# A change to a kernel

A Trainium2 kernel in raw Bass. Each change is traced through the code before it is run; then its result is given, and at the end why.

## The inputs

The reference program's inputs, by name, type and shape:

~~~text
L0_attn_x: float32 [16, 256, 256]
L0_attn_w_q: float32 [256, 256]
L0_attn_b_q: float32 [256]
L0_attn_w_k: float32 [256, 256]
L0_attn_b_k: float32 [256]
L0_attn_w_v: float32 [256, 256]
L0_attn_b_v: float32 [256]
L0_attn_w_g: float32 [256, 256]
L0_attn_b_g: float32 [256]
L0_attn_w_o: float32 [256, 256]
L0_attn_b_o: float32 [256]
L0_attn_gn_weight: float32 [256]
L0_attn_gn_bias: float32 [256]
L0_ffn_router_w: float32 [8, 256]
L0_ffn_gate_up_proj: float32 [8, 256, 1024]
L0_ffn_down_proj: float32 [8, 512, 256]
L0_ffn_shared_gate_w: float32 [256, 512]
L0_ffn_shared_up_w: float32 [256, 512]
L0_ffn_shared_down_w: float32 [512, 256]
~~~

## The kernel

This version passes the check below. Parts that the changes do not touch are left out, as marked.

~~~python
from contextlib import ExitStack
import numpy as np
import concourse.bass as bass
from concourse import mybir
F32 = mybir.dt.float32
F32R = mybir.dt.float32r
I32 = mybir.dt.int32
ALU = mybir.AluOpType
ACT = mybir.ActivationFunctionType
X = mybir.AxisListType.X
P = 128
SEQS, SEQ, D = 16, 256, 256
HEADS = 8
HD = D // HEADS
HALF = HD // 2
PAIRS = SEQS // 2
TOK = 2 * SEQ
TILES = TOK // P
NTILE = SEQS * SEQ // P
KT = D // P
EXPERTS, FF = 8, 512
FT = FF // P
SLOTS = NTILE + EXPERTS - 1
TOKENS = SEQS * SEQ
RING = 4
# ... lines 26 to 31 left out
def build(nc, x, w_q, b_q, w_k, b_k, w_v, b_v, w_g, b_g, w_o, b_o, gn_w, gn_b, router_w,
          gate_up, down, sh_gate, sh_up, sh_down, rotation, squares, token_seats, free_seats, out):
    ctx = ExitStack()
    with ctx:
        def scratch(name, shape, dt=F32):
            return nc.dram_tensor(name, shape, dt, kind="Internal").ap()
        def f32(ap):
            return ap.bitcast(F32)
# ... lines 40 to 45 stand in the diff
        ident = sb("ident", [P, P])
        causal = sb("causal", [P, P])
        before = sb("before", [P, P])
# ... lines 49 to 51 left out
        minus_half = sb("minus_half", [P, TILES * HEADS])
# ... lines 53 to 55 left out
        norm_w = sb("norm_w", [P, D])
        norm_b = sb("norm_b", [P, D])
# ... lines 58 to 71 left out
        powed = sb("powed", [P, TILES])
        powed1 = sb("powed1", [P, TILES])
        zero = sb("zero", [P, EXPERTS])
        region = sb("region", [P, EXPERTS])
        seat = sb("seat", [P, RING, SEAT], I32)
        dest = sb("dest", [P, RING], I32)
        places = ExitStack()
        with places:
            p_sb = tensors(places)
            retT = p_sb("retT", [P, 2, TOK])
            y = p_sb("y", [P, TILES, D])
            yT = p_sb("yT", [P, 2, KT, TOK], F32R)
            x_res = p_sb("x_res", [P, TILES, D])
            x1T = p_sb("x1T", [P, 2, KT, TOK], F32R)
            x1 = p_sb("x1", [P, TILES, D])
# ... lines 87 to 99 left out
        sb = tensors(ctx)
        w_dn = sb("w_dn", [P, EXPERTS, FT, D])
        w_gu = sb("w_gu", [P, EXPERTS, KT, 2 * FF])
        w_gu_hi = sb("w_gu_hi", [P, EXPERTS, KT, 2 * FF], F32R)
        first = ExitStack()
        with first:
# ... lines 106 to 116 left out
            with ExitStack() as shared:
# ... lines 118 to 121 left out
                gate = s_sb("gate", [P, TILES, D])
            s_sb = sb
            xz = s_sb("xz", [P, RING, 2 * D])
# ... lines 125 to 148 left out
            zs = sb("zs", [P, TILES, D])
            var = sb("var", [P, TILES * HEADS])
            var_e = sb("var_e", [P, TILES * HEADS])
            rstd = sb("rstd", [P, TILES * HEADS])
            stats = sb("stats", [P, TILES, 6])
            mv = sb("mv", [P, TILES, 2])
            ln_e = sb("ln_e", [P, TILES])
            ln_r = sb("ln_r", [P, TILES])
            lgT = sb("lgT", [EXPERTS, TOK])
        duo = [ctx.enter_context(nc.psum_tensor(f"duo{i}", [P, 2, 512], F32)) for i in range(4)]
        sim_duo = (duo[1], duo[3], duo[0])
        def new(name):
            return ctx.enter_context(nc.semaphore(name))
        class sig:
            apart = new("apart")
# ... lines 164 to 186 left out
            gate_ok = new("gate_ok")
# ... lines 188 to 190 left out
            av_ps = new("av_ps")
# ... lines 192 to 196 left out
            rstd_ok = new("rstd_ok")
            rn_ok = new("rn_ok")
            y_w = new("y_w")
            y_b = new("y_b")
            y_ok = new("y_ok")
# ... lines 202 to 211 left out
            x1_ok = new("x1_ok")
            x1_out = new("x1_out")
            x1T_ps = new("x1T_ps")
# ... lines 215 to 220 left out
            h_lo = new("h_lo")
# ... lines 222 to 225 left out
            dn_ps = new("dn_ps")
            zs_ok = new("zs_ok")
            zs_out = new("zs_out")
            zero_ok = new("zero_ok")
            zrow_out = new("zrow_out")
# ... lines 231 to 242 left out
            egu_in = [new(f"egu_in{e}") for e in range(EXPERTS)]
            edn_in = new("edn_in")
            ew_hi = new("ew_hi")
            ew_lo = new("ew_lo")
            ew_lo2 = new("ew_lo2")
            xsT_ps = new("xsT_ps")
# ... lines 249 to 253 left out
            dest_ok = new("dest_ok")
# ... lines 255 to 260 left out
            lne2_ok = new("lne2_ok")
            lnr2_ok = new("lnr2_ok")
# ... lines 263 to 268 stand in the diff
        def apart(eng):
# ... lines 270 to 275 stand in the diff
            for t in range(3):
                step(t)
            with eng.Fori(3, PAIRS - 1) as t:
                step(t)
            for t in range(PAIRS - 1, PAIRS + 2):
# ... lines 281 to 291 left out
        def tile_rows(dram, t, q):
            v = dram.rearrange("(t q p) d -> t p q d", q=q, p=P)
            return v[t] if isinstance(t, int) else v[bass.ds(t, 1)].rearrange("a p q d -> (a p) q d")
# ... lines 295 to 300 left out
        def over(ap, n):
            return bass.AP(ap.tensor, ap.offset, [list(ap.ap[0]), [0, n], *[list(a) for a in ap.ap[1:]]])
# ... lines 303 to 306 left out
        def _(sp):
# ... lines 308 to 324 left out
            sp.dma_start(norm_w[:, :], spread(gn_w)).then_inc(sig.c_in, 16)
            sp.dma_start(norm_b[:, :], spread(gn_b)).then_inc(sig.c_in, 16)
            sp.dma_start(seat_d, free_seats).then_inc(sig.free_out, 16)
            def down_in(first_, after):
                for e in range(first_, after):
                    sp.dma_start(w_dn[:, e, :, :], down[e].rearrange("(k p) n -> p k n", p=P))\
                        .then_inc(sig.edn_in, 16)
            def step(t):
                if has(t + 1):
                    sp.wait_ge(sig.xT_ps, at(t + 1))
                    sp.dma_start(x_in[:, :, :], tile_rows(x, t + 1, TILES)).then_inc(sig.xin, 16)
                if has(t - 1):
                    sp.wait_ge(sig.x1_ok, at(TILES * (t - 1)))
# ... lines 338 to 344 stand in the diff
                        sp.dma_start(w_gu[:, e, :, :], gate_up[e].rearrange("(k p) n -> p k n", p=P))\
                            .then_inc(sig.egu_in[e], 16)
# ... lines 347 to 353 stand in the diff
                    for side in range(2):
                        sp.wait_ge(sig.split_hi, at(4 * t + 2 * side + 2))
                        apart(sp)
                        sp.wait_ge(sig.split_lo, at(4 * t + 2 * side + 2))
                        apart(sp)
                        sp.wait_ge(sig.stack_in, at(192 * t))
                        for part, places in enumerate((slice(1, 3), slice(0, 4, 3))):
                            sp.dma_start(rot_d[side, part].rearrange("e p n -> p e n"), prod[:, side, places, :])\
                                .then_inc(sig.rot_out[side], 16)
                    for side in range(2):
                        sp.wait_ge(sig.rot_out[side], at(32 * (t + 1)))
                        apart(sp)
                        sp.wait_ge(sig.s_ps, at(8 * t))
                        for group, part in enumerate(((0, 1, 0), (0, 0, 1))[side]):
                            for e in range(2):
                                lo = HD * group + HALF * e
# ... lines 370 to 381 stand in the diff
                    apart(sp)
                    row = sp.value_load(slot_ri[0:1, one(s)], min_val=0, max_val=SEATS - P)
# ... lines 384 to 396 stand in the diff
        @block.scalar
        def _(act):
# ... lines 399 to 423 left out
            def step(t):
# ... lines 425 to 454 left out
                if isinstance(t, int) and t == PAIRS + 1:
                    act.wait_ge(sig.o_ps, 2 * PAIRS)
# ... lines 457 to 459 left out
                if has(t - 2):
# ... lines 461 to 463 left out
                    nc.scalar.activation(lgT[:, :], duo[2][0:EXPERTS, 0, :], ACT.Copy).then_inc(sig.lgT_ok, 1)
                    for j in range(FT):
                        act.wait_ge(sig.gu_ps, at(2 * FT * p + 2 * j + 1))
                        act.wait_ge(sig.h_ok, at(FT * p + j - 1))
                        nc.scalar.activation(s_act[:, j % 2, :], duo[j % 2][:, 0, :], ACT.Silu)\
                            .then_inc(sig.sact_ok, 1)
# ... lines 470 to 479 stand in the diff
                        act.wait_ge(sig.yT_ps, at(p + 1))
                        act.wait_ge(sig.o_ps, at(2 * p))
                        nc.scalar.activation(yT[:, 0, k, :], duo[3][:, k, :], ACT.Copy)\
                            .then_inc(sig.yT_hi, 1)
# ... lines 484 to 497 stand in the diff
            def later_weights_hi():
                act.wait_ge(sig.raw_in, 16 * 5)
                nc.scalar.activation(wo[:, 0, :, :], raw_o[:, :, :], ACT.Copy).then_inc(sig.w_hi, 1)
                nc.scalar.activation(wsgu[:, :, 0, :, :], raw_gu[:, :, :, :], ACT.Copy).then_inc(sig.w_hi, 1)
                nc.scalar.activation(wsd[:, 0, :, :], raw_d[:, :, :], ACT.Copy).then_inc(sig.w_hi, 1)
                act.wait_ge(sig.wrT_ps, 1)
                nc.scalar.activation(wr[:, 0, :, :], duo[2][:, 0, 0:KT * EXPERTS].rearrange("p (k e) -> p k e", k=KT),
                                     ACT.Copy).then_inc(sig.w_hi, 1)
            def split_hi(t, side):
                for e in range(2):
                    act.wait_ge(sig.turned_ok, at(4 * t + 2 * side + e + 1))
                    nc.scalar.activation(prod[:, side, 1 + e, :].bitcast(F32R), prod[:, side, 3 * e, :], ACT.Copy)\
                        .then_inc(sig.split_hi, 1)
            def h_hi(p, j):
                act.wait_ge(sig.h_ok, at(FT * p + j + 1))
                act.wait_ge(sig.dn_ps, at(2 * p))
                nc.scalar.activation(hT[:, 0, j, :], h[:, j % 2, :], ACT.Copy)\
                    .then_inc(sig.h_hi, 1)
            pipeline(act, step)
            act.wait_ge(sig.gu_ps, 2 * FT * PAIRS)
# ... lines 518 to 524 stand in the diff
                    act.wait_ge(sig.eg_ps, at(2 * s))
                    nc.scalar.activation(xsT[:, 0, :, :], duo[3][:, 0, 0:D].rearrange("p (k n) -> p k n", k=KT),
                                         ACT.Copy).then_inc(sig.xsT_hi, 1)
            def slot_step(s, r, u):
                if is_slot(s):
                    act.wait_ge(sig.eg_ps, at(2 * s + 1))
                    act.wait_ge(sig.eh_ok, at(s))
                    nc.scalar.activation(e_act[:, :], duo[r % 2][:, 0, :], ACT.Silu, scale=f32(seat[:, r, :])[:, 2:3])\
# ... lines 533 to 542 left out
        def _(pool):
            nc.gpsimd.memset(minus_half[:, :], -0.5).then_inc(sig.zero_ok, 1)
            nc.gpsimd.memset(minus_one[:, :], -1.0).then_inc(sig.zero_ok, 1)
            nc.gpsimd.memset(inv_e[:, :], float(np.exp(-1.0))).then_inc(sig.zero_ok, 1)
            nc.gpsimd.memset(y[0:1, 0:2, :], 0.0).then_inc(sig.zero_ok, 1)
# ... lines 548 to 553 stand in the diff
                    for side in range(2):
                        pool.wait_ge(sig.prod_ok, at(4 * t + 2 * side + 2))
                        nc.gpsimd.tensor_tensor(prod[:, side, 0, :], prod[:, side, 0, :], prod[:, side, 1, :],
                                                ALU.subtract).then_inc(sig.turned_ok, 1)
                        nc.gpsimd.tensor_tensor(prod[:, side, 3, :], prod[:, side, 3, :], prod[:, side, 2, :],
                                                ALU.add).then_inc(sig.turned_ok, 1)
                if has(t - 1):
                    p = t - 1
                    pool.wait_ge(sig.var_ok, at(2 * p + 2))
                    apart(pool)
# ... lines 564 to 579 stand in the diff
                if isinstance(t, int) and t == PAIRS + 1:
                    expert_rest(3)
# ... lines 582 to 584 left out
                if has(t - 1):
                    p = t - 1
                    pool.wait_ge(sig.mv_ok, at(TILES * (p + 1)))
                    apart(pool)
                    nc.gpsimd.tensor_scalar(ln_e[:, :], mv[:, :, 1], EPS, None, ALU.add).then_inc(sig.lne_ok, 1)
                    pool.wait_ge(sig.lne_ok, at(p + 1))
                    pool.wait_ge(sig.x1_ok, at(TILES * p))
# ... lines 592 to 599 left out
            def take_seats(p):
# ... lines 601 to 608 left out
                nc.gpsimd.tensor_scalar(powed1[:, :], powed[:, :], 1.0, None, ALU.add).then_inc(sig.pow1_ok, 1)
# ... lines 610 to 613 left out
                apart(pool)
                pool.wait_ge(sig.score_ok, at(p + 1))
                apart(pool)
                pool.wait_ge(sig.place_ok, at(p + 1))
                apart(pool)
                for q in range(TILES):
# ... lines 620 to 629 stand in the diff
                    apart(pool)
                    pool.wait_ge(sig.seat_in[r], at(16 * (u + 1)))
                    apart(pool)
                    pool.indirect_dma_start(xz[:, r, :], None, xz_d,
                                            bass.IndirectOffsetOnAxis(ap=seat[:, r, 0:1], axis=0))\
                        .then_inc(sig.xz_in[r], 16)
                    pool.wait_ge(sig.out_done[r], at(16 * u))
                    apart(pool)
                    nc.gpsimd.tensor_copy(dest[:, r:r + 1], seat[:, r, 1:2]).then_inc(sig.dest_ok, 1)
            def slot_step(s, r, u):
                gather(s + 2, *ahead(r, u, 2))
                if is_slot(s - 1):
# ... lines 642 to 644 left out
                    nc.gpsimd.tensor_scalar(ln2_e[:, :], mv2[:, 1:2], EPS, None, ALU.add).then_inc(sig.lne2_ok, 1)
# ... lines 646 to 649 left out
                if is_slot(s - 1):
                    pool.wait_ge(sig.of_ok, at(s))
                    apart(pool)
                    pool.wait_ge(sig.dest_ok, at(s))
                    apart(pool)
                    if is_slot(s - 2):
                        c, turn = ahead(r, u, -2)
                        pool.wait_ge(sig.out_done[c], at(16 * (turn + 1)))
# ... lines 658 to 665 stand in the diff
            def x_lo(t):
                for k in range(KT):
                    dve.wait_ge(sig.xT_hi, at(2 * t + k + 1))
                    dve.wait_ge(sig.vg_ps, at(TILES * t))
                    nc.vector.tensor_tensor(xT[:, 1, k, :], duo[3][:, k, :], f32(xT[:, 0, k, :]), ALU.subtract)\
# ... lines 671 to 687 left out
            nc.vector.scalar_tensor_tensor(out=b_heads, in0=each(mean_b[:, :], HD), scalar=-1.0 / HD,
                                           in1=b_heads, op0=ALU.mult, op1=ALU.add).then_inc(sig.center, 1)
# ... lines 690 to 692 left out
            def step(t):
                if has(t - 1):
                    p = t - 1
                    for j in range(8):
                        dve.wait_ge(sig.s_off, at(8 * p + j + 1))
                        dve.wait_ge(sig.av_ps, at(4 * p + j // 2 - 1))
                        src = sim_duo[j % 3][:, :, :].rearrange("p h (b q) -> p h b q", q=P)[:, :, 0::3, :]
                        mask = bass.AP(causal[:, :].tensor, 0, [[P, P], [0, 2], [0, 2], [1, P]])
                        nc.vector.tensor_tensor(sims[:, j % 4, :, 0::2, :], src, mask, ALU.mult)\
# ... lines 702 to 710 stand in the diff
                        side, e = s // 2, s % 2
                        dve.wait_ge(sig.qk_ps, at(4 * t + s + 1))
                        dve.wait_ge(sig.rot_out[side], at(32 * t))
                        for f in range(2):
                            place_ = (0, 2)[f] if e == 0 else (3, 1)[f]
                            last = nc.vector.scalar_tensor_tensor(
# ... lines 717 to 720 left out
                        last.then_inc(sig.prod_ok, 1)
# ... lines 722 to 738 left out
                if has(t):
# ... lines 740 to 742 left out
                    for q in range(TILES):
                        dve.wait_ge(sig.vg_ps, at(TILES * t + q + 1))
                        dve.wait_ge(sig.av_ps, at(4 * t))
                        dve.wait_ge(sig.gate_ok, at(TILES * t))
                        nc.vector.tensor_tensor(vg[:, q, :], duo[q // 2][:, q % 2, :], bias_vg[:, :], ALU.add)\
# ... lines 748 to 750 left out
                if isinstance(t, int) and t == 0:
                    later_weights_lo()
# ... lines 753 to 767 stand in the diff
                        dve.wait_ge(sig.gu_ps, at(2 * FT * p + 2 * j + 2))
                        dve.wait_ge(sig.sact_ok, at(FT * p + j + 1))
                        dve.wait_ge(sig.h_hi, at(FT * p + j - 1))
                        dve.wait_ge(sig.h_lo, at(FT * p + j - 1))
                        nc.vector.tensor_tensor(h[:, j % 2, :], duo[j % 2][:, 1, :], s_act[:, j % 2, :], ALU.mult)\
                            .then_inc(sig.h_ok, 1)
                        if j:
                            h_lo(p, j - 1)
                        if j == 1:
# ... lines 777 to 785 stand in the diff
                        dve.wait_ge(sig.yT_hi, at(KT * p + k + 1))
                        nc.vector.tensor_tensor(yT[:, 1, k, :], duo[3][:, k, :], f32(yT[:, 0, k, :]), ALU.subtract)\
                            .then_inc(sig.yT_lo, 1)
# ... lines 789 to 815 stand in the diff
                    dve.wait_ge(sig.xb_ok, at(p + 1))
                    nc.vector.tensor_tensor(
                        x_res[:, 2 * i:2 * i + 2, :], duo[0][:, i, :].rearrange("p (q n) -> p q n", q=2),
                        x_res[:, 2 * i:2 * i + 2, :], ALU.add)\
                        .then_inc(sig.z_ok, 1)
            def statistics(p):
                for q in range(TILES):
                    dve.wait_ge(sig.z_ok, at(2 * p + q // 2 + 1))
                    nc.vector.bn_stats(stats[:, q, :], x_res[:, q, :]).then_inc(sig.st_ok, 1)
                for q in range(TILES):
                    dve.wait_ge(sig.st_ok, at(TILES * p + q + 1))
                    apart(dve)
                    dve.wait_ge(sig.lne_ok, at(p))
                    apart(dve)
                    nc.vector.bn_aggr(mv[:, q, :], stats[:, q, :]).then_inc(sig.mv_ok, 1)
# ... lines 831 to 840 stand in the diff
                for n, (lo_, raw_, hi_) in enumerate((
                        (wo[:, 1, :, :], raw_o[:, :, :], wo[:, 0, :, :]),
# ... lines 843 to 847 left out
                    nc.vector.tensor_tensor(lo_, raw_, f32(hi_), ALU.subtract).then_inc(sig.w_lo, 1)
            def split_lo(t, side):
                for e in range(2):
                    dve.wait_ge(sig.split_hi, at(4 * t + 2 * side + e + 1))
                    nc.vector.tensor_tensor(prod[:, side, 3 * e, :], prod[:, side, 3 * e, :], prod[:, side, 1 + e, :],
                                            ALU.subtract).then_inc(sig.split_lo, 1)
            def h_lo(p, j):
                dve.wait_ge(sig.h_hi, at(FT * p + j + 1))
                nc.vector.tensor_tensor(hT[:, 1, j, :], h[:, j % 2, :], f32(hT[:, 0, j, :]), ALU.subtract)\
                    .then_inc(sig.h_lo, 1)
# ... lines 858 to 907 left out
            def find_seats(p):
# ... lines 909 to 916 left out
                nc.vector.tensor_tensor(spot[:, :, :], ranks, start[:, 0:TILES, :], ALU.add).then_inc(sig.route, 1)
                dve.wait_ge(sig.route, at(ROUTE * p + 11))
                dve.wait_ge(sig.hot_ok, at(p + 1))
                nc.vector.tensor_tensor(spot[:, :, :], spot[:, :, :], hot[:, :, :], ALU.mult).then_inc(sig.route, 1)
                dve.wait_ge(sig.route, at(ROUTE * p + 12))
                nc.vector.tensor_reduce(place[:, :], spot[:, :, :], X, ALU.add).then_inc(sig.route, 1)
                dve.wait_ge(sig.route, at(ROUTE * p + 13))
# ... lines 924 to 931 stand in the diff
                    nc.vector.tensor_tensor(xsT[:, 1, :, :], duo[3][:, 0, 0:D].rearrange("p (k n) -> p k n", k=KT),
                                            f32(xsT[:, 0, :, :]), ALU.subtract).then_inc(sig.xsT_lo, 1)
            def slot_step(s, r, u):
                if is_slot(s):
# ... lines 936 to 938 left out
                    nc.vector.scalar_tensor_tensor(out=eh[:, :], in0=duo[r % 2][:, 1, :], scalar=f32(seat[:, r, :])[:, 2:3],
                                                   in1=e_act[:, :], op0=ALU.mult, op1=ALU.mult).then_inc(sig.eh_ok, 1)
# ... lines 941 to 960 left out
        def _(pe):
            mm = nc.tensor.matmul
            def three(out_, left, right, kt, start=True, stop=True):
                for k in range(kt):
                    for n, (a, b) in enumerate(PASSES):
                        last = mm(out_, left(a, k), right(b, k), start=start and k == 0 and n == 0,
                                  stop=stop and k == kt - 1 and n == len(PASSES) - 1)
                return last
            def x_transposes(t):
# ... lines 970 to 972 left out
                for k in range(KT):
                    for q in range(TILES):
                        last = nc.tensor.transpose(duo[3][:, k, q * P:(q + 1) * P], x_in[:, q, k * P:(k + 1) * P], ident[:, :])
# ... lines 976 to 979 left out
            def similarities(p, j):
# ... lines 981 to 992 left out
                for i in range(2):
                    head = 2 * hp + i
                    for kb in range(2):
                        lo = SEQ * b + P * kb
                        last = mm(sim_duo[j % 3][:, i, SEQ * kb:SEQ * (kb + 1)], stack[1][:, head, lo:lo + P],
                                  stack[0][:, head, SEQ * b:SEQ * (b + 1)], start=True, stop=True)
                last.then_inc(sig.s_ps, 1)
            def values(p, a):
# ... lines 1001 to 1005 left out
                for kb in range(2):
                    for i in range(4):
                        ring, half = (2 * a + i // 2) % 4, i % 2
                        lo = SEQ * b + P * kb
                        rhs = sims[:, ring, half, 0:2, :] if kb == 0 else sims[:, ring, half, 2:3, :]
                        last = mm(duo[2][HD * i:HD * (i + 1), g, lo:SEQ * (b + 1)],
# ... lines 1012 to 1015 left out
            def step(t):
# ... lines 1017 to 1032 left out
                if has(t - 1):
# ... lines 1034 to 1037 left out
                    for g in range(2):
                        for q in range(TILES):
                            last = nc.tensor.transpose(duo[3][:, q // 2, D * (q % 2) + P * g:D * (q % 2) + P * (g + 1)],
                                                       retT[:, g, q * P:(q + 1) * P], ident[:, :])
                    last.then_inc(sig.rn_ps, 1)
                if has(t - 2):
                    p = t - 2
                    pe.wait_ge(sig.x1_ok, at(TILES * (p + 1)))
                    pe.wait_ge(sig.retT_ok, at(2 * (p + 2) if has(p + 1) else 2 * (p + 1)))
# ... lines 1047 to 1053 stand in the diff
                if has(t):
                    for q in range(TILES):
# ... lines 1056 to 1058 left out
                if isinstance(t, int) and t == 0:
                    pe.wait_ge(sig.raw_in, 16 * 5)
                    for k in range(KT):
                        last = nc.tensor.transpose(duo[2][:, 0, k * EXPERTS:(k + 1) * EXPERTS], raw_r[:, k * P:(k + 1) * P],
                                                   ident[0:EXPERTS, 0:EXPERTS])
                    last.then_inc(sig.wrT_ps, 1)
# ... lines 1065 to 1067 left out
                if has(t - 2):
# ... lines 1069 to 1073 left out
                    for j in range(FT):
                        if j == 2:
                            pe.wait_ge(sig.lgT_ok, at(p + 1))
                            apart(pe)
                            for q in range(TILES):
                                last = nc.tensor.transpose(duo[2][:, 1, q * EXPERTS:(q + 1) * EXPERTS],
# ... lines 1080 to 1094 left out
                        else:
                            pe.wait_ge(sig.sact_ok, at(FT * p + j - 1))
                            pe.wait_ge(sig.h_ok, at(FT * p + j - 1))
                        for i in range(2):
                            three(duo[j % 2][:, i, :], lambda part, k: wsgu[:, i, part, k, j * P:(j + 1) * P],
# ... lines 1100 to 1106 stand in the diff
                            last = nc.tensor.transpose(duo[3][:, k, q * P:(q + 1) * P], y[:, q, k * P:(k + 1) * P], ident[:, :])
                    last.then_inc(sig.yT_ps, 1)
                if is_last(t):
# ... lines 1110 to 1116 left out
            def shared_down(p):
                pe.wait_ge(sig.h_hi, at(FT * (p + 1)))
                pe.wait_ge(sig.h_lo, at(FT * (p + 1)))
                pe.wait_ge(sig.route, at(ROUTE * p + 11))
                for q in range(TILES):
                    last = three(duo[2][:, q // 2, D * (q % 2):D * (q % 2 + 1)],
# ... lines 1123 to 1126 left out
            def output(p):
# ... lines 1128 to 1131 left out
                if has(p - 1):
                    pe.wait_ge(sig.h_ok, at(FT * p))
                pe.wait_ge(sig.s_diag, at(8 * (p + 1)))
                for q in range(TILES):
                    last = three(duo[0][:, q // 2, D * (q % 2):D * (q % 2 + 1)],
                                 lambda part, k: yT[:, part, k, q * P:(q + 1) * P],
                                 lambda part, k: wo[:, part, k, :], KT)
                    if q % 2:
                        last.then_inc(sig.o_ps, 1)
# ... lines 1141 to 1147 stand in the diff
                    last.then_inc(sig.xsT_ps, 1)
            gu_flat = (w_gu_hi[:, :, :, :].rearrange("p e k n -> p (e k n)"),
                       w_gu[:, :, :, :].rearrange("p e k n -> p (e k n)").bitcast(F32R))
# ... lines 1151 to 1153 left out
            def slot_step(s, r, u):
                if is_slot(s):
# ... lines 1156 to 1160 left out
                    for half in range(2):
                        three(duo[r % 2][:, half, :], lambda part, k: xsT[:, part, k, :],
                              lambda part, k: gu_flat[part][:, bass.ds(e * (KT * 2 * FF) + (k * 2 + half) * FF, FF)],
                              KT).then_inc(sig.eg_ps, 1)
                slot_transposes(s + 1, *ahead(r, u, 1))
                if is_slot(s - 1):
                    pe.wait_ge(sig.ehT_ok, at(s))
# ... lines 1168 to 1173 stand in the diff
                                  start=(f == 0), stop=(f == FT - 1))
                    last.then_inc(sig.ed_ps, 1)
                if is_slot(s):
                    pe.wait_ge(sig.eh_ok, at(s + 1))
                    pe.wait_ge(sig.ehT_ok, at(s))
                    for f in range(FT):
# ... lines 1180 to 1190 stand in the diff
    start, stop = f(0.0), f(1.0)
    xs_ = np.linspace(start, stop, HALF, dtype=f)
# ... lines 1193 to 1237 left out
~~~

## The check

Each version is built for the chip and then run in the instruction-level simulator with its race detector on. The run must end, and the outputs must be finite and agree with the reference within bounds. A version can fail by a data race, a semaphore race, a deadlock, NaN or inf, wrong values, a read of memory that it has not written, or a refusal by the build. The simulator fills memory that was never written with NaN and refuses most reads of bytes that still belong to an earlier tile.

## Change 1, to the kernel above

~~~diff
--- before.py
+++ after.py
@@ -40,6 +40,7 @@
         def tensors(stack):
             return lambda name, shape, dt=F32: stack.enter_context(nc.sbuf_tensor(name, shape, dt))
         rot_d = scratch("rot_d", [2, 2, 2, P, TOK])
+        x1_d = scratch("x1_d", [TOKENS + 1, D])
         xz_d = scratch("xz_d", [TOKENS + 1, 2 * D])
         seat_d = scratch("seat_d", [SEATS, SEAT], I32)
         sb = tensors(ctx)
@@ -263,6 +264,7 @@
             of_ok = new("of_ok")
             seat_in = [new(f"seat_in{i}") for i in range(RING)]
             xz_in = [new(f"xz_in{i}") for i in range(RING)]
+            x_only_in = [new(f"x_only_in{i}") for i in range(2)]
             out_done = [new(f"out_done{i}") for i in range(RING)]
         def at(value):
             return max(value, 0) if isinstance(value, int) else value
@@ -270,6 +272,10 @@
             eng.sem_inc(sig.apart, 1)
         def has(i):
             return not isinstance(i, int) or 0 <= i < PAIRS
+        def is_short(t):
+            return isinstance(t, int) and t in (1, PAIRS)
+        def x1_of(p):
+            return x_res if isinstance(p, int) and p == PAIRS - 1 else x1
         def is_last(t):
             return isinstance(t, int) and t == PAIRS
         def pipeline(eng, step):
@@ -338,7 +344,10 @@
                     sp.dma_start(x_res[:, :, :], tile_rows(x, t - 1, TILES)).then_inc(sig.xres_in, 16)
                 if has(t - 2):
                     sp.wait_ge(sig.x1_ok, at(TILES * (t - 1)))
-                    sp.dma_start(tile_rows(xz_d[0:TOKENS, 0:D], t - 2, TILES), x1[:, :, :]).then_inc(sig.x1_out, 16)
+                    sp.dma_start(tile_rows(xz_d[0:TOKENS, 0:D], t - 2, TILES), x1_of(t - 2)[:, :, :])\
+                        .then_inc(sig.x1_out, 16)
+                    sp.dma_start(tile_rows(x1_d[0:TOKENS, :], t - 2, TILES), x1_of(t - 2)[:, :, :])\
+                        .then_inc(sig.x1_out, 16)
                 if isinstance(t, int) and t == PAIRS:
                     sp.wait_ge(sig.av_ps, 4 * PAIRS)
                     for e in range(EXPERTS):
@@ -347,7 +356,9 @@
                     sp.wait_ge(sig.o_ps, 2 * PAIRS)
                     down_in(0, 4)
                 if isinstance(t, int) and t == PAIRS + 1:
-                    down_in(4, 5)
+                    sp.wait_ge(sig.x1_out, 32 * PAIRS)
+                    sp.wait_ge(sig.zs_ok, 2 * (PAIRS - 1))
+                    down_in(7, 8)
                     sp.wait_ge(sig.gu_ps, 2 * FT * PAIRS)
                     down_in(5, 7)
                 if has(t):
@@ -370,12 +381,16 @@
                                 sp.dma_start(f32(stack[side][lo:lo + HALF, :, :]),
                                              rot_d[side, part, e].rearrange("(h i) n -> i h n", i=HALF))\
                                     .then_inc(sig.stack_in, 16)
-                if has(t - 2):
-                    sp.wait_ge(sig.zs_ok, at(2 * (t - 1)))
-                    sp.dma_start(tile_rows(xz_d[0:TOKENS, D:2 * D], t - 2, TILES), zs[:, :, :]).then_inc(sig.zs_out, 16)
+                if has(t - 2) and has(t - 1):
+                    sums_out(t - 2)
+            def sums_out(p):
+                sp.wait_ge(sig.zs_ok, at(2 * (p + 1)))
+                sp.dma_start(tile_rows(xz_d[0:TOKENS, D:2 * D], p, TILES), zs[:, :, :]).then_inc(sig.zs_out, 16)
             pipeline(sp, step)
             def seat_load(s, r, u):
                 if is_slot(s):
+                    sp.wait_ge(sig.xz_in[r], at(16 * u))
+                    apart(sp)
                     sp.wait_ge(sig.eh_ok, at(s - RING + 1))
                     apart(sp)
                     sp.wait_ge(sig.dest_ok, at(s - RING + 1))
@@ -384,13 +399,14 @@
                     sp.dma_start(seat[:, r, :], seat_d[bass.ds(row, P), :]).then_inc(sig.seat_in[r], 16)
             def slot_step(s, r, u):
                 seat_load(s + 3, *ahead(r, u, 3))
-            sp.wait_ge(sig.x1_out, 16 * PAIRS)
-            down_in(7, 8)
             sp.wait_ge(sig.plan_ok, 2)
             sp.wait_ge(sig.scat, 16 * NTILE)
             seat_load(0, 0, 0)
             seat_load(1, 1, 0)
             seat_load(2, 2, 0)
+            sums_out(PAIRS - 1)
+            sp.wait_ge(sig.x1_out, 32 * PAIRS)
+            down_in(4, 5)
             slot_pipeline(sp, slot_step)
             for r in range(RING):
                 sp.wait_ge(sig.out_done[r], 16 * ((SLOTS - r + RING - 1) // RING))
@@ -470,10 +486,6 @@
                         if j:
                             h_hi(p, j - 1)
                     h_hi(p, FT - 1)
-                if is_last(t):
-                    act.wait_ge(sig.av_ps, 4 * PAIRS)
-                    expert_hi(0)
-                    expert_hi(1)
                 if has(t - 1):
                     p = t - 1
                     for k in range(KT):
@@ -484,14 +496,15 @@
                 if has(t):
                     for q in range(TILES):
                         act.wait_ge(sig.vg_ok, at(TILES * t + q + 1))
-                        act.wait_ge(sig.y_ok, at(t))
+                        act.wait_ge(sig.y_ok, at(2 * t))
                         nc.scalar.activation(gate[:, q, :], vg[:, q, D:2 * D], ACT.Silu)\
                             .then_inc(sig.gate_ok, 1)
                 if has(t + 1):
                     x_hi(t + 1)
                 if is_last(t):
-                    expert_hi(2)
-                    expert_hi(3)
+                    act.wait_ge(sig.av_ps, 4 * PAIRS)
+                    for e in range(4):
+                        expert_hi(e)
             def expert_hi(e):
                 act.wait_ge(sig.egu_in[e], 16)
                 nc.scalar.activation(w_gu_hi[:, e, :, :], w_gu[:, e, :, :], ACT.Copy).then_inc(sig.ew_hi, 1)
@@ -518,7 +531,10 @@
             expert_hi(5)
             expert_hi(6)
             act.wait_ge(sig.dn_ps, 2 * PAIRS)
-            expert_hi(7)
+            for k in range(KT):
+                act.wait_ge(sig.egu_in[EXPERTS - 1], 16)
+                nc.scalar.activation(w_gu_hi[:, EXPERTS - 1, k, :], w_gu[:, EXPERTS - 1, k, :], ACT.Copy)\
+                    .then_inc(sig.ew_hi, 1)
             def rows_hi(s):
                 if is_slot(s):
                     act.wait_ge(sig.xsT_ps, at(s + 1))
@@ -548,6 +564,7 @@
             pool.wait_ge(sig.zero_ok, 4)
             pool.dma_start(xz_d[TOKENS:TOKENS + 1, :], y[0:1, 0:2, :].rearrange("p q d -> p (q d)"))\
                 .then_inc(sig.zrow_out, 16)
+            pool.dma_start(x1_d[TOKENS:TOKENS + 1, :], y[0:1, 0, :]).then_inc(sig.zrow_out, 16)
             pool.wait_ge(sig.c_in, at(16 * N_IN))
             def step(t):
                 if has(t):
@@ -564,16 +581,21 @@
                     nc.gpsimd.tensor_scalar(var_e[:, :], var[:, :], EPS, None, ALU.add).then_inc(sig.eps_ok, 1)
                     pool.wait_ge(sig.eps_ok, at(p + 1))
                     pool.wait_ge(sig.rn_ok, at(2 * p))
-                    nc.gpsimd.tensor_tensor(rstd[:, :], var_e[:, :], minus_half[:, :], ALU.pow).then_inc(sig.rstd_ok, 1)
-                    pool.wait_ge(sig.rn_ok, at(2 * p + 2))
-                    nc.gpsimd.tensor_tensor(y[:, :, :], y[:, :, :], over(norm_w[:, :], TILES), ALU.mult)\
-                        .then_inc(sig.y_w, 1)
-                    pool.wait_ge(sig.y_w, at(p + 1))
-                    nc.gpsimd.tensor_tensor(y[:, :, :], y[:, :, :], over(norm_b[:, :], TILES), ALU.add)\
-                        .then_inc(sig.y_b, 1)
-                    pool.wait_ge(sig.y_b, at(p + 1))
-                    pool.wait_ge(sig.gate_ok, at(TILES * (p + 1)))
-                    nc.gpsimd.tensor_tensor(y[:, :, :], y[:, :, :], gate[:, :, :], ALU.mult).then_inc(sig.y_ok, 1)
+                    for i in range(2):
+                        half = slice(16 * i, 16 * i + 16)
+                        nc.gpsimd.tensor_tensor(rstd[:, half], var_e[:, half], minus_half[:, half], ALU.pow)\
+                            .then_inc(sig.rstd_ok, 1)
+                    if not is_short(t):
+                        for i in range(2):
+                            two = y[:, 2 * i:2 * i + 2, :]
+                            pool.wait_ge(sig.rn_ok, at(2 * p + i + 1))
+                            nc.gpsimd.tensor_tensor(two, two, over(norm_w[:, :], 2), ALU.mult).then_inc(sig.y_w, 1)
+                            pool.wait_ge(sig.y_w, at(2 * p + i + 1))
+                            nc.gpsimd.tensor_tensor(two, two, over(norm_b[:, :], 2), ALU.add).then_inc(sig.y_b, 1)
+                            pool.wait_ge(sig.y_b, at(2 * p + i + 1))
+                            pool.wait_ge(sig.gate_ok, at(TILES * (p + 1)))
+                            nc.gpsimd.tensor_tensor(two, two, gate[:, 2 * i:2 * i + 2, :], ALU.mult)\
+                                .then_inc(sig.y_ok, 1)
                     pool.wait_ge(sig.xres_in, at(16 * (p + 1)))
                     nc.gpsimd.tensor_tensor(x_res[:, :, :], x_res[:, :, :], over(bias_o[:, :], TILES),
                                             ALU.add).then_inc(sig.xb_ok, 1)
@@ -620,10 +642,9 @@
                     pool.indirect_dma_start(seat_d, bass.IndirectOffsetOnAxis(ap=place_i[:, q:q + 1], axis=0),
                                             stage[:, q, :], None).then_inc(sig.scat, 16)
             pipeline(pool, step)
-            pool.wait_ge(sig.zrow_out, 16)
+            pool.wait_ge(sig.zrow_out, 32)
             pool.wait_ge(sig.plan_ok, 2)
-            pool.wait_ge(sig.x1_out, 16 * PAIRS)
-            pool.wait_ge(sig.zs_out, 16 * PAIRS)
+            pool.wait_ge(sig.x1_out, 32 * PAIRS)
             def gather(s, r, u):
                 if is_slot(s):
                     pool.wait_ge(sig.sum_ok, at(s - RING + 1))
@@ -658,8 +679,18 @@
                         apart(pool)
                     pool.indirect_dma_start(out, bass.IndirectOffsetOnAxis(ap=dest[:, b:b + 1], axis=0),
                                             of[:, b % 2, :], None).then_inc(sig.out_done[b], 16)
-            gather(0, 0, 0)
-            gather(1, 1, 0)
+            for s in range(2):
+                pool.wait_ge(sig.seat_in[s], 16)
+                pool.indirect_dma_start(xz[:, s, 0:D], None, x1_d,
+                                        bass.IndirectOffsetOnAxis(ap=seat[:, s, 0:1], axis=0))\
+                    .then_inc(sig.x_only_in[s], 16)
+                nc.gpsimd.tensor_copy(dest[:, s:s + 1], seat[:, s, 1:2]).then_inc(sig.dest_ok, 1)
+            pool.wait_ge(sig.zs_out, 16 * PAIRS)
+            for s in range(2):
+                pool.wait_ge(sig.xsT_ps, s + 1)
+                pool.indirect_dma_start(xz[:, s, :], None, xz_d,
+                                        bass.IndirectOffsetOnAxis(ap=seat[:, s, 0:1], axis=0))\
+                    .then_inc(sig.xz_in[s], 16)
             slot_pipeline(pool, slot_step)
         @block.vector
         def _(dve):
@@ -702,9 +733,10 @@
                             .then_inc(sig.s_diag, 1)
                 if has(t - 2) and (has(t - 1) or has(t)):
                     statistics(t - 2)
-                if has(t - 2) and not has(t):
+                if is_last(t):
                     first_norm(t - 2)
                 if isinstance(t, int) and t == PAIRS + 1:
+                    expert_lo(0)
                     expert_lo(2)
                 if has(t):
                     for s in range(4):
@@ -753,15 +785,25 @@
                 if has(t - 1):
                     p = t - 1
                     if isinstance(p, int) and p == 0:
-                        dve.wait_ge(sig.zrow_out, 16)
+                        dve.wait_ge(sig.zrow_out, 32)
                     for i in range(2):
-                        dve.wait_ge(sig.rstd_ok, at(p + 1))
+                        dve.wait_ge(sig.rstd_ok, at(2 * p + i + 1))
                         dve.wait_ge(sig.yT_ps, at(p))
                         nc.vector.tensor_tensor(
                             y[:, 2 * i:2 * i + 2, :].rearrange("p q (h d) -> p (q h) d", d=HD),
                             duo[3][:, i, :].rearrange("p (h d) -> p h d", d=HD),
                             each(rstd[:, 16 * i:16 * i + 16], HD), ALU.mult)\
                             .then_inc(sig.rn_ok, 1)
+                        if is_short(t):
+                            two = y[:, 2 * i:2 * i + 2, :]
+                            dve.wait_ge(sig.rn_ok, 2 * p + i + 1)
+                            nc.vector.tensor_tensor(two, two, over(norm_w[:, :], 2), ALU.mult).then_inc(sig.y_w, 1)
+                            dve.wait_ge(sig.y_w, 2 * p + i + 1)
+                            nc.vector.tensor_tensor(two, two, over(norm_b[:, :], 2), ALU.add).then_inc(sig.y_b, 1)
+                            dve.wait_ge(sig.y_b, 2 * p + i + 1)
+                            dve.wait_ge(sig.gate_ok, TILES * (p + 1))
+                            nc.vector.tensor_tensor(two, two, gate[:, 2 * i:2 * i + 2, :], ALU.mult)\
+                                .then_inc(sig.y_ok, 1)
                 if has(t - 2):
                     p = t - 2
                     for j in range(FT):
@@ -777,9 +819,9 @@
                             choose(p)
                         if j == 2:
                             find_seats(p)
+                    h_lo(p, FT - 1)
                     if isinstance(p, int) and p == PAIRS - 1:
                         plan_slots()
-                    h_lo(p, FT - 1)
                 if has(t - 1):
                     p = t - 1
                     for k in range(KT):
@@ -789,27 +831,26 @@
                 if is_last(t):
                     output_sum(t - 1)
                     statistics(t - 1)
-                if has(t - 2):
-                    shared_sum(t - 2)
+                    first_norm(t - 1)
+                if has(t - 2) and has(t - 1):
+                    for i in range(2):
+                        shared_sum(t - 2, i)
                 if has(t + 1):
                     x_lo(t + 1)
                 if has(t - 1) and not is_last(t):
                     output_sum(t - 1)
-                if is_last(t):
-                    expert_lo(0)
             def expert_lo(e):
                 dve.wait_ge(sig.ew_hi, e + 1)
                 nc.vector.tensor_tensor(w_gu[:, e, :, :].bitcast(F32R), w_gu[:, e, :, :], f32(w_gu_hi[:, e, :, :]),
                                         ALU.subtract).then_inc(sig.ew_lo, 1)
-            def shared_sum(p):
-                for i in range(2):
-                    dve.wait_ge(sig.dn_ps, at(2 * p + i + 1))
-                    dve.wait_ge(sig.x1_ok, at(TILES * (p + 1)))
-                    dve.wait_ge(sig.zs_out, at(16 * p))
-                    nc.vector.tensor_tensor(
-                        zs[:, 2 * i:2 * i + 2, :], duo[2][:, i, :].rearrange("p (q n) -> p q n", q=2),
-                        x1[:, 2 * i:2 * i + 2, :], ALU.add)\
-                        .then_inc(sig.zs_ok, 1)
+            def shared_sum(p, i):
+                dve.wait_ge(sig.dn_ps, at(2 * p + i + 1))
+                dve.wait_ge(sig.x1_ok, at(TILES * (p + 1)))
+                dve.wait_ge(sig.zs_out, at(16 * p))
+                nc.vector.tensor_tensor(
+                    zs[:, 2 * i:2 * i + 2, :], duo[2][:, i, :].rearrange("p (q n) -> p q n", q=2),
+                    x1_of(p)[:, 2 * i:2 * i + 2, :], ALU.add)\
+                    .then_inc(sig.zs_ok, 1)
             def output_sum(p):
                 for i in range(2):
                     dve.wait_ge(sig.o_ps, at(2 * p + i + 1))
@@ -831,10 +872,11 @@
             def first_norm(p):
                 for q in range(TILES):
                     dve.wait_ge(sig.lnr_ok, at(p + 1))
-                    dve.wait_ge(sig.x1_out, at(16 * p))
-                    dve.wait_ge(sig.x1T_ps, at(p))
-                    dve.wait_ge(sig.zs_ok, at(2 * p))
-                    nc.vector.tensor_scalar(x1[:, q, :], x_res[:, q, :], mv[:, q, 0:1], ln_r[:, q:q + 1],
+                    if x1_of(p) is x1:
+                        dve.wait_ge(sig.x1_out, at(32 * p))
+                        dve.wait_ge(sig.x1T_ps, at(p))
+                        dve.wait_ge(sig.zs_ok, at(2 * p))
+                    nc.vector.tensor_scalar(x1_of(p)[:, q, :], x_res[:, q, :], mv[:, q, 0:1], ln_r[:, q:q + 1],
                                             ALU.subtract, ALU.mult).then_inc(sig.x1_ok, 1)
             def later_weights_lo():
                 dve.wait_ge(sig.raw_in, 16 * 5)
@@ -924,8 +966,14 @@
                 dve.wait_ge(sig.scat, at(16 * TILES * p))
                 nc.vector.tensor_copy(place_i[:, :], place[:, :]).then_inc(sig.place_ok, 1)
             pipeline(dve, step)
-            for e in range(5, EXPERTS):
-                expert_lo(e)
+            expert_lo(5)
+            expert_lo(6)
+            shared_sum(PAIRS - 1, 0)
+            for k in range(KT):
+                dve.wait_ge(sig.ew_hi, EXPERTS + k)
+                nc.vector.tensor_tensor(w_gu[:, EXPERTS - 1, k, :].bitcast(F32R), w_gu[:, EXPERTS - 1, k, :],
+                                        f32(w_gu_hi[:, EXPERTS - 1, k, :]), ALU.subtract).then_inc(sig.ew_lo, 1)
+            shared_sum(PAIRS - 1, 1)
             def rows_lo(s):
                 if is_slot(s):
                     dve.wait_ge(sig.xsT_hi, at(s + 1))
@@ -1047,7 +1095,8 @@
                     pe.wait_ge(sig.zs_ok, at(2 * p))
                     for k in range(KT):
                         for q in range(TILES):
-                            last = nc.tensor.transpose(duo[2][:, k, q * P:(q + 1) * P], x1[:, q, k * P:(k + 1) * P], ident[:, :])
+                            last = nc.tensor.transpose(duo[2][:, k, q * P:(q + 1) * P], x1_of(p)[:, q, k * P:(k + 1) * P],
+                                                       ident[:, :])
                     last.then_inc(sig.x1T_ps, 1)
                 if isinstance(t, int) and t == 0:
                     pe.wait_ge(sig.w_lo, 2)
@@ -1100,7 +1149,7 @@
                                   lambda part, k: x1T[:, part, k, :], KT).then_inc(sig.gu_ps, 1)
                 if has(t - 1):
                     p = t - 1
-                    pe.wait_ge(sig.y_ok, at(p + 1))
+                    pe.wait_ge(sig.y_ok, at(2 * (p + 1)))
                     pe.wait_ge(sig.rn_ok, at(2 * (p + 1)))
                     for k in range(KT):
                         for q in range(TILES):
@@ -1141,7 +1190,10 @@
             pipeline(pe, step)
             def slot_transposes(s, r, u):
                 if is_slot(s):
-                    pe.wait_ge(sig.xz_in[r], at(16 * (u + 1)))
+                    if isinstance(s, int) and s < 2:
+                        pe.wait_ge(sig.x_only_in[s], 16)
+                    else:
+                        pe.wait_ge(sig.xz_in[r], at(16 * (u + 1)))
                     pe.wait_ge(sig.xsT_lo, at(s))
                     for k in range(KT):
                         last = nc.tensor.transpose(duo[3][:, 0, k * P:(k + 1) * P], xz[:, r, k * P:(k + 1) * P], ident[:, :])
@@ -1168,6 +1220,8 @@
                     apart(pe)
                     pe.wait_ge(sig.sum_ok, at(s - 1))
                     apart(pe)
+                    if isinstance(s, int) and s == 1:
+                        pe.wait_ge(sig.edn_in, 16 * EXPERTS)
                     e = expert_of(s - 1)
                     for f in range(FT):
                         last = mm(duo[2][:, 1, 0:D], ehT[:, f, :], dn_flat[:, bass.ds(e * (FT * D) + f * D, D)],
@@ -1180,11 +1234,10 @@
                         last = nc.tensor.transpose(duo[2][:, 0, f * P:(f + 1) * P], eh[:, f * P:(f + 1) * P], ident[:, :])
                     last.then_inc(sig.ehT_ps, 1)
             pe.wait_ge(sig.plan_ok, 2)
-            pe.wait_ge(sig.edn_in, 16 * EXPERTS)
-            pe.wait_ge(sig.ew_hi, EXPERTS)
-            pe.wait_ge(sig.ew_lo, 5)
+            slot_transposes(0, 0, 0)
+            pe.wait_ge(sig.ew_hi, EXPERTS + 1)
+            pe.wait_ge(sig.ew_lo, 6)
             pe.wait_ge(sig.ew_lo2, 3)
-            slot_transposes(0, 0, 0)
             slot_pipeline(pe, slot_step)
 def tables():
     f = np.float32
~~~

### Trace

1. Hunks in order.
 - New DRAM `x1_d` [4097, 256]; new semaphores `x_only_in[0..1]`; helpers `is_short` (t = 1 or 8) and `x1_of` (`x_res` for pair 7, else `x1`).
 - sp: two DMAs per pair on `x1_out` (32 per pair). `down_in(7,8)` moves into t=9 and `down_in(4,5)` moves after the pipeline. `sums_out(7)` moves after three seat loads. `seat_load` waits `xz_in[r]`.
 - act: experts 0..3 together at the end of t=8, the gate waits `y_ok` 2t, expert 7 in two halves.
 - pool: second zero row, `rstd` and `y` in halves, no `y` work in short steps. Slots 0 and 1 are gathered first from `x1_d`, then from `xz_d`.
 - dve: `y` chain in short steps; `expert_lo(0)`, `first_norm(7)`, `shared_sum(7)` and `plan_slots` move; expert 7 in halves.
 - PE: transposes read `x1_of(p)`; `y_ok` is doubled; `x_only_in`, `edn_in` and `ew_*` waits are moved or recounted.

2. `x1_out` counts. Pair p adds 32 after `x1_ok` reaches 4(p+1). `first_norm(p)` for p ≤ 6 waits 32p: 0 for p=0, 96 for p=3, 192 for p=6. Could pair p's own DMAs satisfy it? No, they need this norm's `x1_ok`. Pair 7 skips the wait, so DMAs of pairs 6 and 7 may overlap, but every later wait asks for 256, the full total. The Trainium skill's DMA page warns that two transfers in flight on one semaphore can satisfy a wait early; a wait for the sum of all of them is not exposed to that.

3. Does `w_dn` still overwrite nothing live? The `places` stack closes before `w_dn` is allocated, so bytes per partition align as: `retT` 0–4096, `y` to 8192, `yT` to 16384, `x_res` to 20480, `x1T` to 28672, `x1` to 32768. Each expert of `w_dn` is 4·256·4 = 4096 bytes. Expert 4 is `x_res`, expert 7 is `x1`, and 5–6 are `x1T`.
 - Expert 7: `x1` is last used by pair 6. Its stores are covered by `x1_out` 256, its sum by `zs_ok` 14, and its transposes precede that sum through `dn_ps`.
 - Expert 4: `x_res` now carries pair 7. `sums_out(7)` waits `zs_ok` 16, and `x1_out` 256 follows; the PE transposes precede `dn_ps` 16, hence `zs_ok` 16. The new ordering of these two loads matches the swapped owner.
 - `edn_in` still totals 4+1+2+1 = 8 loads.

4. `first_norm(7)` writes `x_res` from `x_res`, equal addresses, one row at a time. `statistics(7)` read it before, through `mv_ok` and `lnr_ok`. Does `lnr_ok` 8 arrive within t=8? Pool's t=8 step has p=7, waits `mv_ok` 32 and `x1_ok` 28, and `first_norm(6)` gave 28 earlier in dve's t=8. PE at t=9 waits `x1_ok` 32, then reads `x_res`. This closes without a cycle.

5. Two engines now increment `y_w`, `y_b` and `y_ok`. dve does p=0 (to 2), pool p=1..6 (to 14), dve p=7 (to 16). Can the hand-over mix? Pool's first new increment waits `rn_ok` 3; the dve instruction that gives 3 waited `yT_ps` 1, and PE's transposes waited `y_ok` 2. At p=7 dve waits `yT_ps` 7, which follows `y_ok` 14. A middle pair, p=3: pool waits `rn_ok` 7 and 8, `y_w` 7 and 8. Ordered.
 dve newly reads `norm_w` and `norm_b`: it waits `rstd_ok`, which pool gives after `c_in` for all inputs. The operands are SBUF float32 `[P, 2, D]`, legal for VectorE. The gate's wait `y_ok` 2t covers both halves.

6. `rstd` halves are columns 0–15 and 16–31 of 32, matching `each(rstd[:, 16 * i:16 * i + 16], HD)`. dve waits 2p+i+1; pool rewrites after `rn_ok` 2p. Zero rows: both DMAs read `y[0:1]`, and dve's first `y` write waits `zrow_out` 32.

7. Expert counts. act gives 7 + 2 = 9 = `EXPERTS + 1`. dve does 0, 2, 5, 6 and two halves: `ew_lo` 6. The halves wait `ew_hi` 8 and 9. `ew_lo2` stays 3. `expert_lo(0)` and `expert_lo(2)` at t=9 need `ew_hi` 1 and 3, which act gives at the end of t=8. No cycle in sight: act's yT copy of pair 7 needs only `yT_ps` and `o_ps`.

8. The two halves of `shared_sum(7)` now sit around the expert 7 splits, one before them and one after. On PSUM, `duo[2]` is next written by the eh transposes after `eh_ok` 1, a later dve instruction than `shared_sum(7, 1)`. The early `slot_transposes(0)` writes only `duo[3]`; its previous readers are pair 7's `yT` splits, and `output(7)` needs their result on the same PE queue.

9. Slot start. sp loads seats 0–2 before blocking in `sums_out(7)`. Pool gathers `xz[:, 0, 0:D]`; PE transposes it after `x_only_in[0]`. Pool then waits `xsT_ps` 1 before rewriting those bytes, so the write after read is ordered. For slot 1, PE's `slot_step(0)` calls `slot_transposes(1)`, which waits `x_only_in[1]`, not `xz_in[1]`; pool's wait `xsT_ps` 2 is met and there is no cycle. This needs s=0 and s=1 as Python ints; pool's `is_slot(s - 2)` guards also need them so.
 `seat_load(4)` waits `xz_in[0]` 16, since the second gather still reads `seat[:, 0, 0:1]`. The scale in `seat` is safe for act: PE's `x_only_in` wait follows pool's `seat_in` wait.

10. Who orders the reader of `xz[:, 0, D:2*D]` after the second gather? Formerly PE's `xz_in[r]` wait stood ahead of everything in a slot; for slots 0 and 1 it no longer does. PE's `slot_transposes(2)` waits `xz_in[2]`, but the Trainium skill's DMA page gives no completion order between DMAs on one queue. The slot's sum on dve is in lines 941–960, left out. A wait on `xz_in[r]` there would close the question. The printed lines show no unordered reader.

11. Does the earlier `xz` write meet a tensor of the closed `shared` stack? `gate` is done: `x1_out` 256 follows pair 7's `y`, output and norm. Seats follow `plan_ok`, which now follows `h_lo(7, 3)`, so `h` reads are over too. Lines 118–121 are left out; no printed line puts a live tensor under `xz`.

12. `edn_in` at s=1 precedes the first matmul that reads `w_dn`, because slot 0's down product runs in `slot_step(1)`. sp reaches `down_in(4,5)` after `zs_ok` 16, which depends on no slot work.

13. Every printed count and reuse agrees. The riskiest access is the second gather into slots 0 and 1: its write over the transposed half closes with `pool.wait_ge(sig.xsT_ps, s + 1)`, while its reader's wait lies in omitted lines. The forecast is a pass, with a data race on that half as the main alternative.

Verdict before the run: it passes the check (chance of passing: 69 in 100).

### Result

The version passed the check.

## Why change 1 passed

A near version failed with a semaphore race:

~~~text
SemaphoreRace: SP (I-327) waits for semaphore $151 x1_out >= 112, which can be met by SP (I-307) (incremented it to 112) and also by SP (I-325) (incremented it to 128): on hardware the wait may pass after either.
~~~

From that version to this one (the hunks that bear on the fault; 8 others are left out):

~~~diff
--- before.py
+++ after.py
@@ -348,4 +347,6 @@
                     sp.dma_start(tile_rows(xz_d[0:TOKENS, 0:D], t - 2, TILES), x1_of(t - 2)[:, :, :])\
                         .then_inc(sig.x1_out, 16)
+                    sp.dma_start(tile_rows(x1_d[0:TOKENS, :], t - 2, TILES), x1_of(t - 2)[:, :, :])\
+                        .then_inc(sig.x1_out, 16)
                 if isinstance(t, int) and t == PAIRS:
                     sp.wait_ge(sig.av_ps, 4 * PAIRS)
@@ -356,5 +357,5 @@
                     down_in(0, 4)
                 if isinstance(t, int) and t == PAIRS + 1:
-                    sp.wait_ge(sig.x1_out, 16 * (PAIRS - 1))
+                    sp.wait_ge(sig.x1_out, 32 * PAIRS)
                     sp.wait_ge(sig.zs_ok, 2 * (PAIRS - 1))
                     down_in(7, 8)
@@ -403,5 +406,5 @@
             seat_load(2, 2, 0)
             sums_out(PAIRS - 1)
-            sp.wait_ge(sig.x1_out, 16 * PAIRS)
+            sp.wait_ge(sig.x1_out, 32 * PAIRS)
             down_in(4, 5)
             slot_pipeline(sp, slot_step)
@@ -876,5 +874,5 @@
                     dve.wait_ge(sig.lnr_ok, at(p + 1))
                     if x1_of(p) is x1:
-                        dve.wait_ge(sig.x1_out, at(16 * p))
+                        dve.wait_ge(sig.x1_out, at(32 * p))
                         dve.wait_ge(sig.x1T_ps, at(p))
                         dve.wait_ge(sig.zs_ok, at(2 * p))
~~~

The fragile place is sp's wait at t = 9, ahead of `down_in(7, 8)`, which overwrites the bytes of `x1`. `first_norm(7)` writes `x_res` and skips `dve.wait_ge(sig.x1_out, ...)`, so pair 7's store can be issued while pair 6's is in flight on the same semaphore. In the kernel before the change, `first_norm` waited `at(16 * p)`, 112 for pair 7, and kept the two apart.

The near version had one store per pair and waited `16 * (PAIRS - 1)` = 112 after both were issued. The message names exactly this: I-307 brings `x1_out` to 112 and I-325 to 128, and the wait may pass after either. It does not state the damage; expert 7's load could overwrite `x1` while pair 6's store still reads it, where the two run on different DMA engines (not run).

This version has two stores per pair and waits `32 * PAIRS` = 256, the full total, which no subset of stores can meet. The rule behind the message: a wait must not be satisfiable by an increment that it did not count and that is ordered neither after the wait nor after the increments that it counted. The Trainium skill's DMA page agrees: with two DMAs in flight on one semaphore, the later one's early engine completions can fill the count. For p ≤ 6 `first_norm(p)` still waits `32 * p`; pair p's own stores need its `x1_ok`.

The trace in hindsight. The forecast was right. Step 2 decided it: pairs 6 and 7 may overlap, yet every later wait asks for 256. Step 13 ranked the second gather as the riskiest access instead; the near run broke on `x1_out`.

Step 10's doubt rested on the left-out sum on dve: the pass shows no race reported in the simulator there, and settles nothing about the chip. Step 11 rested on left-out allocations, step 9 on the unseen `slot_pipeline` passing 0 and 1 as Python ints, step 8's `duo[3]` ordering on the unseen head of `output`, and step 7 on unseen splits for `ew_lo2` and expert 4.

To carry over. When a change drops the wait that kept successive DMAs on one semaphore apart, recheck every later wait on that semaphore: a partial count can now be met by the wrong DMA, unless that DMA is ordered after the wait or after the DMAs that it counted, while a wait for the total of all issued DMAs cannot.
